# A change to a kernel

A Trainium2 kernel in raw Bass. Each change is traced through the code before it is run; then its result is given, and at the end why.

## The inputs

The reference program's inputs, by name, type and shape:

~~~text
x: float32 [1, 512, 512]
ctx_1024: float32 [1, 8192, 512]
itok_BxS_0_4095: int32 [1, 512]
itok_BxS2_1_4095: int32 [1, 8192]
L0_xattn_W_q: float32 [512, 512]
L0_xattn_b_q: float32 [512]
L0_xattn_W_kv: float32 [512, 1024]
L0_xattn_b_kv: float32 [1024]
L0_xattn_W_o: float32 [512, 512]
L0_xattn_b_o: float32 [512]
L0_attn_w_qkv: float32 [512, 1536]
L0_attn_w_o: float32 [512, 512]
L0_attn_log_scale: float32 [16]
L0_ffn_router_w: float32 [32, 512]
L0_ffn_router_bias: float32 [32]
L0_ffn_gate_w: float32 [32, 128, 512]
L0_ffn_up_w: float32 [32, 128, 512]
L0_ffn_down_w: float32 [32, 512, 128]
L0_ffn_sgate_w: float32 [512, 512]
L0_ffn_sup_w: float32 [512, 512]
L0_ffn_sdown_w: float32 [512, 512]
~~~

## The kernel

This version passes the check below. Parts that the changes do not touch are left out, as marked.

~~~python
import itertools
import math
from contextlib import ExitStack
import concourse.bass as bass
from concourse import mybir
F32 = mybir.dt.float32
F32R = mybir.dt.float32r
I32 = mybir.dt.int32
ALU = mybir.AluOpType
ACT = mybir.ActivationFunctionType
AX = mybir.AxisListType.X
T = 512
D = 512
NKEY = 8192
NCH = 16
NE = 36
SCALE = 1.0 / math.sqrt(32.0)
EPS = 1e-5
# ... lines 19 to 26 stand in the diff
    def __init__(self, e, sem):
        self.e, self.sem, self.n, self.seen = e, sem, 0, {}
    def wait(self, *marks):
        for m in marks:
            if m is None:
                continue
            if isinstance(m, list):
                self.wait(*m)
                continue
            sem, value = m
            if self.seen.get(id(sem), 0) < value:
                self.e.wait_ge(sem, value)
                self.seen[id(sem)] = value
    def sig(self, ins):
        self.n += 1
        ins.then_inc(self.sem, 1)
        return (self.sem, self.n)
    def last(self):
        return (self.sem, self.n) if self.n else None
class Lane:
    def __init__(self, sem):
        self.sem, self.n = sem, 0
    def dma(self, q, out, in_):
        out, in_ = (a.bitcast(F32) if a.dtype == F32R else a for a in (out, in_))
        q.e.dma_start(out, in_).then_inc(self.sem, 16)
        self.n += 16
        return (self.sem, self.n)
def build(nc, A, out):
    top = ExitStack()
    with top:
        def sem(name):
            return top.enter_context(nc.semaphore(name))
        PE = Engine(nc.tensor, sem("pe_done"))
        DV = Engine(nc.vector, sem("dve_done"))
        AC = Engine(nc.scalar, sem("act_done"))
        PL = Engine(nc.gpsimd, sem("pool_done"))
        SP = Engine(nc.sync, sem("sp_done"))
        lanes = []
        def lane(name):
            lanes.append(Lane(sem(name)))
            return lanes[-1]
# ... lines 68 to 76 left out
        def split(src, hi, lo, ready, free=None, lo_engine=None):
            AC.wait(ready, free)
            m = AC.sig(nc.scalar.copy(hi, src))
            x = lo_engine or DV
            x.wait(ready, free, m)
            return x.sig(x.e.tensor_tensor(lo, src, hi.bitcast(F32), ALU.subtract))
        def mm3(o, lh, ll, rh, rl, nk, first=True, last=True, between=None):
            for k in range(nk):
                for i, (a_, b_) in enumerate(((lh, rh), (lh, rl), (ll, rh))):
# ... lines 86 to 90 left out
        kscr = nc.dram_tensor("kscr", (4, NCH, 2, 128, 512), F32, kind="Internal").ap()
        vscr = nc.dram_tensor("vscr", (4, NCH, 128, 512), F32, kind="Internal").ap()
        cscr = nc.dram_tensor("cscr", (8, 2, 2, 16, 2, 512), F32, kind="Internal").ap()
        qscr = nc.dram_tensor("qscr", (4, 128, 4, 512), F32, kind="Internal").ap()
        wscr = nc.dram_tensor("wscr", (NE, 512), F32, kind="Internal").ap()
        PS = top.enter_context(nc.psum_tensor("PS", [128, 8, 512], F32))
        base, sbp = stack()
        ident = sbp("ident", [128, 128])
        cst = sbp("cst", [128, 48])
        ones = sbp("ones", [128, 32])
        X = sbp("X", [128, 4, 512])
        st6 = sbp("st6", [128, 4, 6])
        mv = sbp("mv", [128, 4, 2])
        rstd = sbp("rstd", [128, 4])
        epst = sbp("epst", [128, 1])
        hpi = sbp("hpi", [128, 1])
        ex = sbp("ex", [128, 4])
        l_c = lane("l_const")
        l_a = lane("l_a")
        l_b = lane("l_b")
        l_w = lane("l_w")
        t_const = l_c.dma(SP, ident[:, :], A["c_ident"])
        t_const = l_c.dma(SP, cst[:, :], A["cst"])
# ... lines 114 to 121 stand in the diff
        def normalize(src, xn, t, ready):
            DV.wait(ready)
            m = DV.sig(nc.vector.bn_stats(st6[:, t, :], src[:, t, :]))
            DV.wait(m)
            m = DV.sig(nc.vector.bn_aggr(mv[:, t, :], st6[:, t, :]))
            AC.wait(m, t_eps)
            m = AC.sig(nc.scalar.activation(rstd[:, t:t + 1], mv[:, t, 1:2], ACT.Sqrt, bias=epst[:, 0:1]))
            DV.wait(m)
            m = DV.sig(nc.vector.reciprocal(rstd[:, t:t + 1], rstd[:, t:t + 1]))
            DV.wait(m)
            return DV.sig(nc.vector.tensor_scalar(xn[:, t, :], src[:, t, :], mv[:, t, 0:1], rstd[:, t:t + 1],
                                                  ALU.subtract, ALU.mult))
        def transpose_tile(xn, hT, lT, t, ready):
            PE.wait(ready, t_const)
            for c in range(4):
                ins = nc.tensor.transpose(PS[:, 4 + t, c * 128:(c + 1) * 128], xn[:, t, c * 128:(c + 1) * 128], ident[:, :])
            cols = slice(t * 128, (t + 1) * 128)
            return split(PS[:, 4 + t, :].rearrange("p (c n) -> p c n", c=4), hT[:, :, cols], lT[:, :, cols], PE.sig(ins))
        def transpose_split(blk, hT, lT, ready, free=None):
            PE.wait(ready, t_const, free)
# ... lines 142 to 147 left out
            for c in range(4):
                done.append(split(PS[:, c, :], hT[:, c, :], lT[:, c, :], tr[c], free))
# ... lines 150 to 152 left out
        R = [sbc(f"R{i}", [128, 4, 512], F32R) for i in range(4)]
        cs2 = sbc("cs2", [128, 2, 4, 512])
        two, sbt = stack()
        Wh = sbt("Wh", [128, 4, 1024], F32R)
        Wl = sbt("Wl", [128, 4, 1024], F32R)
        khd = [sbt(f"khd{i}", [128, 4, 768], F32R) for i in range(2)]
        kh = [x_[:, :, 0:512] for x_ in khd]
        kl = sbt("kl", [128, 4, 512], F32R)
        qe = sbt("qe", [128, 4, 512])
        nmT = sbt("nmT", [128, 512], F32R)
        s1, sb1 = stack()
        mpart = sb1("mpart", [128, 16, 4, NCH])
        qh = sb1("qh", [128, 4, 512], F32R)
        ql = sb1("ql", [128, 4, 512], F32R)
        rel = [sb1(f"rel{i}", [128, 2, 2, 256]) for i in range(2)]
        l_q = lane("l_q")
        def write_parts(q, ln, parts, first=0):
            for i, p_ in enumerate(parts):
                m_ = ln.dma(q, qscr[first + i], p_[:, :, :])
            return m_
        def Qs(p_, ix, cols=slice(0, 512)):
            x_ = (Wh, Wl)[ix // 8]
            o_ = ix % 8 * 512
            return x_[p_, o_ // 1024, o_ % 1024 + cols.start:o_ % 1024 + cols.stop]
        s1b, sbx = stack()
        y = [sbx(f"y{i}", [128, 4, 512]) for i in range(1)]
        yh, yl = R[0:2], R[2:4]
        kr = [sbx(f"kr{i}", [128, 4, 512]) for i in range(2)]
        ks, vo = sbx("ks", [128, 4, 512]), [sbx("vo", [128, 4, 512])]
        cs = [sbx(f"cs{i}", [128, 2, 512]) for i in range(2)]
# ... lines 183 to 190 stand in the diff
        l_t = [lane(f"l_table{i}") for i in range(2)]
        wkv_ = A["wkv"].rearrange("(k p) n -> p k n", p=128)
        def load_input(c):
            return l_y.dma(SP, y[0][:, :, :], A["y"][c].rearrange("p (k n) -> p k n", k=4))
        for h in range(2):
# ... lines 196 to 209 stand in the diff
            t_bc = PE.sig(ins)
# ... lines 211 to 268 stand in the diff
                          lambda k: xh[:, k, :], lambda k: xl[:, k, :], 4)
                m_ = PE.sig(ins)
                AC.wait(m_)
                ev.append(AC.sig(nc.scalar.activation(qe[:, g, :], o, ACT.Identity, bias=cst[:, 8 + g:9 + g])))
                if g == 0:
                    ev_sign.append(AC.sig(nc.scalar.activation(sinq, sinv[:, 1024:1536], ACT.Copy, scale=cst[:, 20:21])))
            return m_
# ... lines 276 to 282 stand in the diff
            b_ = DV.sig(nc.vector.tensor_tensor(z, z, sinq, ALU.mult))
# ... lines 284 to 290 stand in the diff
            t_ql = DV.sig(nc.vector.tensor_tensor(ql[:, :, :], qe[:, :, :], qh[:, :, :].bitcast(F32), ALU.subtract))
            SP.wait(qhm[3], t_ql)
            qout.append(write_parts(SP, l_q, (qh, ql)))
        qout = []
        l_cs = [lane(f"l_cs{i}") for i in range(2)]
        l_ko = [lane(f"l_ko{i}") for i in range(2)]
        l_lo = lane("l_lo")
        l_vo = lane("l_vo")
        yin, yhm, ylm, csm = {}, {}, {}, {}
        k_use, kh_out, kl_out, v_out, khm, khd_m, kl_m = {}, {}, {}, {}, {}, {}, {}
        kev, ropes = {}, {}
        halves = [(i + 16) % 32 for i in range(32)]
        maxfree, cycle, half = [None] * 3, [0], {}
        bank = [0, [None, None]]
        slot, events = [0], {}
        def at_slot(n, fn, *a_):
            events.setdefault(n, []).append((fn, a_))
# ... lines 308 to 311 left out
        def load_y(c):
            if c < NCH:
                SP.wait(yhm.get(c - 1), ylm.get(c - 1))
                yin[c] = load_input(c)
        def load_cs(c):
            if c < NCH:
                SP.wait(ropes.get((c - 2, 3)))
                for r in range(0, 128, 32):
                    csm[c] = l_cs[c % 2].dma(SP, cs[c % 2][r:r + 32, :, :],
                                             cscr[c // 2, c % 2].rearrange("s f t n -> (s f) t n"))
        def y_high(c, k):
            AC.wait(yin[c], k_use.get(c - 2))
            yhm[c] = AC.sig(nc.scalar.copy(yh[c % 2][:, k, :], y[0][:, k, :]))
        def y_low(c):
            E = PL if c > 1 else DV
            E.wait(yin[c], k_use.get(c - 2), yhm[c])
            ylm[c] = E.sig(E.e.tensor_tensor(yl[c % 2][:, :, :], y[0][:, :, :], yh[c % 2][:, :, :].bitcast(F32),
                                             ALU.subtract))
# ... lines 330 to 336 stand in the diff
            a = E.sig(E.e.tensor_tensor(x, x, ct[:, 0, :], ALU.mult))
            b_ = E.sig(E.e.tensor_tensor(z, z, ct[:, 1, :], ALU.mult))
            E.wait(a, b_)
            ropes[c, g] = E.sig(E.e.tensor_tensor(x, x, z, ALU.add))
            E.wait(ropes[c, g], max_last.get(c - 2))
            khd_m[c, g] = E.sig(E.e.tensor_tensor(khd[c % 2][:, g, 512:768], x[:, 0:256], x[:, 256:512], ALU.subtract))
            if g == 3:
                load_cs(c + 2)
        def key_high(c, g):
            x_ = khd[c % 2]
            AC.wait(ropes[c, g], max_last.get(c - 2), kh_out.get(c - 2))
            khm[c, g] = AC.sig(nc.scalar.copy(x_[:, g, 0:512], kr[c % 2][:, g, :]))
        def key_low(c):
            PL.wait(khm[c, 3], kl_out.get(c - 1), k_use[-1])
            kl_m[c] = PL.sig(nc.gpsimd.tensor_tensor(kl[:, :, :], kr[c % 2][:, :, :], kh[c % 2][:, :, :].bitcast(F32),
                                                     ALU.subtract))
            SP.wait(khm[c, 3])
            kh_out[c] = l_ko[c % 2].dma(SP, kscr[:, c, 0].rearrange("g p n -> p g n"), kh[c % 2][:, :, :])
            SP.wait(kl_m[c])
            kl_out[c] = l_lo.dma(SP, kscr[:, c, 1].rearrange("g p n -> p g n"), kl[:, :, :])
        def score_pairs(c, g, qp, which, left, right):
            for t in range(2):
                qt = 2 * qp + t
                for hd in range(4):
# ... lines 361 to 363 left out
                    ins = nc.tensor.matmul(o, qh[rows, g, qt * 128:(qt + 1) * 128], khd[c % 2][rows, g, keys],
# ... lines 365 to 370 left out
        def larger(c, g, qp, hp, i, b, *marks):
            DV.wait(*marks)
            for j in range(2):
                for t in range(2):
                    m = DV.sig(nc.vector.tensor_tensor_reduce(
                        out=rel[i][:, j, t, :], in0=PS[:, 2 * b + j, t * 256:(t + 1) * 256], in1=rel[i][:, j, t, :],
                        scale=1.0, scalar=NEG, op0=ALU.add, op1=ALU.max,
# ... lines 378 to 385 left out
        def maxima_2(c, i):
            g, qp = i // 2, i % 2
            r, t_r = half.pop((c, i))
            cycle[0] += 1
            PE.wait(maxfree[r[2]], t_r)
            max_last[c] = m = score_pairs(c, g, qp, 1, r[1], r[2])
            maxfree[r[2]] = t_l = relu(1, r[2], m)
            maxfree[r[1]] = larger(c, g, qp, 1, 0, r[1], m, t_r)
            maxfree[r[0]] = larger(c, g, qp, 0, 1, r[0], t_l)
# ... lines 395 to 401 stand in the diff
        l_nm = [lane(f"l_nm{g}") for g in range(4)]
        t_qst, t_nmg, t_qmx, nm_free = {}, {}, {}, {}
# ... lines 404 to 425 stand in the diff
            AC.wait(PE.sig(ins))
            nm_free[g] = m = AC.sig(nc.scalar.copy(nmT[32 * g:32 * g + 4, :], PS[0:4, 6, :]))
            SP.wait(m, k_use[NCH - 1], k_use[NCH - 2])
            for j, x_ in enumerate((Wh, Wl)):
                t_qmx[g] = l_nm[g].dma(SP, x_[96:97, :, :].rearrange("p a b -> p (a b)")
                                       .rearrange("p (h g n) -> p h g n", h=2, g=4)[:, :, g, :],
                                       nmT[32 * g + 2 * j:32 * g + 2 * j + 2, :])
        kin, vin, qk_use, pv_use = {}, {}, {}, {}
        def load_k(n):
            if n >= NB:
                return
            g, c = n // NCH, n % NCH
            i = n % 3
            SP.wait(pv_use.get(n - 3), qk_use.get(n - 3))
            for row, part in ((0, 0), (32, 0), (64, 1)):
# ... lines 441 to 462 stand in the diff
                for k, (u, m) in enumerate(((0, 9), (1, 4), (1, 9), (2, 4))):
                    at(8 * c + u + d, m - (7 if c == 14 else 0), y_high, c + 1, k)
                at(8 * c + 2 + d, 4 - (7 if c == 14 else 0), y_low, c + 1)
            for g in range(4):
# ... lines 467 to 476 stand in the diff
                    at_slot(m + 9, maxima_out, i // 2)
                    at_slot(m + 17, maxima_rows, i // 2)
        order = [(c, u) for c in range(NCH - 2) for u in range(8)]
        order += [(NCH - 2 + v % 2, 4 * h + u) for h in range(2) for v in range(2) for u in range(4)]
# ... lines 481 to 493 stand in the diff
                H, L = yh[c % 2], yl[c % 2]
                if u < 4:
                    ins = mm3(PS[:, 6 + b, :], lambda k: Wh[:, k, u * 128:(u + 1) * 128],
                              lambda k: Wl[:, k, u * 128:(u + 1) * 128], lambda k: H[:, k, :], lambda k: L[:, k, :], 4,
                              between=tick)
                else:
                    j = u - 4
                    ins = mm3(PS[:, 6 + b, :], lambda k: H[:, k, j * 128:(j + 1) * 128],
                              lambda k: L[:, k, j * 128:(j + 1) * 128], lambda k: Wh[:, k, 512:1024],
                              lambda k: Wl[:, k, 512:1024], 4, between=tick)
                m = PE.sig(ins)
# ... lines 505 to 511 stand in the diff
                else:
                    AC.wait(v_out.get(c - 1))
                    m = AC.sig(nc.scalar.copy(vo[0][:, :, (u - 4) * 128:(u - 3) * 128],
                                              PS[:, 6 + b, :].rearrange("p (g n) -> p g n", g=4)))
                bank[1][b] = m
                tick()
            if u == 7:
# ... lines 519 to 530 stand in the diff
        s2, sb2 = stack()
        P = [sb2(f"P{i}", [128, 4, 512]) for i in range(4)]
        acc = [[sb2(f"acc{g}{i}", [128, 4, 512]) for i in range(2)] for g in range(2)]
        rec = sb2("rec", [128, 512])
        pr2 = sb2("pr2", [128, 512])
        tm2 = sb2("tm2", [128, 512])
        n2 = sb2("n2", [128, 512])
        on = [sb2(f"on{i}", [128, 512]) for i in range(2)]
        t_k1 = [PL.sig(nc.gpsimd.memset(kp[i][96:97, :, :].bitcast(F32), 1.0)) for i in range(3)]
        t_pos = l_a.dma(SP, n2[:, :], A["c_pos"].to_broadcast([128, 512]))
        t_wo = l_w.dma(SP, acc[1][0][:, :, :], A["wo_x"].rearrange("(k p) n -> p k n", p=128))
        def angle_steps():
            ts, tt = nc.gpsimd.tensor_scalar, nc.gpsimd.tensor_tensor
            yield lambda: ts(pr2[:, :], n2[:, :], cst[:, 2:3], None, ALU.mult)
            for g in range(4):
                a = cs2[:, 1, g, :]
# ... lines 547 to 553 stand in the diff
        PL.wait(t_pos, t_ex)
        steps = angle_steps()
        def angle_step(after):
            for step in itertools.islice(steps, 1):
                PL.wait(PL.last(), after)
                PL.sig(step())
        spfree = [None, None, None]
        npair = 0
        Pfree, expm, accm = {}, {}, {}
# ... lines 563 to 569 stand in the diff
            return kt % 8 == 7
        def denominators(g):
            PE.wait(accm[64 * g + 62], accm[64 * g + 61])
            for i in range(2):
                for hd in range(4):
                    ins = nc.tensor.matmul(PS[32 * hd:32 * hd + 32, 7, :], ones[:, :], acc[g % 2][i][:, hd, :],
                                           start=False, stop=i == 1)
            accfree[g % 2] = final[g] = PE.sig(ins)
        def outputs(g):
            DV.wait(final[g])
            m_ = DV.sig(nc.vector.reciprocal(rec[:, :], DEN))
            DV.wait(m_, onm[g])
            free = m_
            o = on[g % 2]
            m_ = DV.sig(nc.vector.tensor_tensor(o[:, :], o[:, :], rec[:, :], ALU.mult))
            DV.wait(m_)
            m_ = DV.sig(nc.vector.tensor_scalar(o[:, :], o[:, :], cst[:, 16 + g:17 + g], None, ALU.add))
            DV.wait(m_)
            m_ = DV.sig(nc.vector.tensor_copy(R[0][:, g, :], o[:, :]))
            DV.wait(m_)
            return free, DV.sig(nc.vector.tensor_tensor(R[1][:, g, :], o[:, :], R[0][:, g, :].bitcast(F32), ALU.subtract))
        onm = {}
        def scores(p):
            s, pr = p // 2, p % 2
# ... lines 594 to 600 stand in the diff
                                       Qs(slice(0, 97), 4 * hd + g), start=True, stop=True)
            m = PE.sig(ins)
            if j == 3:
                qk_use[n] = m
            AC.wait(m, Pfree.get(s - 4), accm.get(s - 4))
            expm[s, pr] = spfree[b] = AC.sig(nc.scalar.activation(
                P[s % 4][:, 2 * pr:2 * pr + 2, :], PS[:, 2 * b:2 * b + 2, :], ACT.Exp, scale=SCALE))
        def add_up(s):
# ... lines 609 to 618 left out
            else:
                DV.wait(accm[before])
                accm[s] = DV.sig(nc.vector.tensor_tensor(a[:, :, :], a[:, :, :], P[s % 4][:, :, :], ALU.add))
        def values(z):
            n, j = z // 4, z % 4
            g, kt = z // 64, z % 64
            PE.wait(vin[n], expm[z, 0], expm[z, 1])
            if kt == 0:
                PE.wait(onm.get(g - 1))
            for hd in range(4):
                ins = nc.tensor.matmul(PS[32 * hd:32 * hd + 32, 6, :], vt[n % 3][:, j, 32 * hd:32 * hd + 32],
                                       P[z % 4][:, hd, :], start=kt == 0, stop=kt == 63)
            if kt == 63:
                m = PE.sig(ins)
                AC.wait(m)
                onm[g] = AC.sig(nc.scalar.copy(on[g % 2][:, :], O))
            if on_pe(kt):
                if kt == 7:
                    PE.wait(dfree)
                for hd in range(4):
                    ins = nc.tensor.matmul(PS[32 * hd:32 * hd + 32, 7, :], ones[:, :], P[z % 4][:, hd, :],
                                           start=kt == 7, stop=False)
            Pfree[z] = pv_use[n] = PE.sig(ins)
            if j == 3:
                load_k(n + 3)
        load_k(2)
        queue, turn = [], 0
        for p in range(2 * total):
            scores(p)
            if p % 2:
# ... lines 649 to 652 left out
                if p // 2 == 8:
                    t_wos = split(acc[1][0][:, :, :], R[2][:, :, :], R[3][:, :, :], t_wo, None, PL)
# ... lines 655 to 657 left out
            for _ in range(1 + (turn % 2 == 0)):
                if len(queue) > 2:
                    z = queue.pop(0)
                    values(z)
# ... lines 662 to 665 left out
        for z in queue:
            values(z)
        AC.wait(PL.last(), t_eps)
        m = AC.sig(nc.scalar.activation(cs2[:, 0, :, :], cs2[:, 1, :, :], ACT.Abs))
        t_sin = AC.sig(nc.scalar.activation(cs2[:, 1, :, :], cs2[:, 1, :, :], ACT.Sin, scale=cst[:, 20:21]))
        AC.wait(m)
        t_cs2 = AC.sig(nc.scalar.activation(cs2[:, 0, :, :], cs2[:, 0, :, :], ACT.Sin, scale=-1.0, bias=hpi[:, 0:1]))
        AC.sig(nc.scalar.activation(rstd[:, 0:1], epst[:, 0:1], ACT.Sqrt))
# ... lines 674 to 682 left out
        l_e = [lane(f"l_e{i}") for i in range(3)]
# ... lines 684 to 689 left out
        QK = [[sbq(f"QK{i}{w_}", [128, 4, 512], F32R) for w_ in "hl"] for i in range(2)]
        def project(extra, xn, hT, lT, between=None):
            if extra is not None:
                for qt in range(4):
                    m_ = DV.sig(nc.vector.tensor_tensor(X[:, qt, :], X[:, qt, :], extra, ALU.add))
                DV.wait(m_)
            norm, done = [], []
            for qt in range(6):
                if qt < 4:
# ... lines 699 to 702 left out
                    m_ = DV.sig(nc.vector.tensor_tensor(X[:, qt, :], X[:, qt, :], PS[:, qt, :], ALU.add))
                    norm.append(normalize(X, xn, qt, m_))
                if qt >= 4:
                    warm(6, 7)
                if qt >= 2:
                    done.append(transpose_tile(xn, hT, lT, qt - 2, norm[qt - 2]))
# ... lines 709 to 719 left out
        l_m = lane("l_m")
# ... lines 721 to 725 left out
        t = l_c.dma(SP, bo, A["b_o"].to_broadcast([128, 512]))
        DV.wait(t)
        t_mask = l_m.dma(SP, mask, A["c_mask"])
        l_w3 = [lane(f"l_w3{i}") for i in range(3)]
        t_w3 = [l_w3[p_].dma(SP, w3[p_][:, :, :], A["w_qkv"].rearrange("(k p) n -> p k n", p=128)[:, :, p_ * 512:(p_ + 1) * 512])
                for p_ in range(3)]
        def split_w3(p_, free=None):
            return split(w3[p_][:, :, :], w3h[p_][:, :, :], w3l[p_][:, :, :], t_w3[p_], free, PL)
# ... lines 734 to 738 left out
        AC.wait(t_const)
        AC.sig(nc.scalar.copy(idr[:, :], ident[:, :]))
        AC.sig(nc.scalar.activation(onr[:, :], ident[:, :], ACT.Identity, scale=0.0, bias=1.0))
        AC.wait(t_mask)
        t_mkr = AC.sig(nc.scalar.copy(mkr[:, :], mask))
        evs, hl2, rot, hi = {}, {}, {}, {}
        def rotate(part, g):
            x, y_ = qk[part][:, g, :], xsw[part][:, g, :]
            DV.wait(evs[part][g], t_xT, t_sin, t_cs2)
            a_ = DV.sig(nc.vector.stream_shuffle(y_, x, halves))
            DV.wait(a_)
            a_ = DV.sig(nc.vector.tensor_tensor(x, x, cs2[:, 0, g, :], ALU.mult))
            b_ = DV.sig(nc.vector.tensor_tensor(y_, y_, cs2[:, 1, g, :], ALU.mult))
            DV.wait(a_, b_)
            rot[part, g] = DV.sig(nc.vector.tensor_tensor(x, x, y_, ALU.add))
        def parts(part, g):
            AC.wait(rot[part, g])
            hi[part, g] = AC.sig(nc.scalar.copy(QK[part][0][:, g, :], qk[part][:, g, :]))
        def low_part(part, g):
            DV.wait(hi[part, g], rot[part, g])
            hl2[part, g] = DV.sig(nc.vector.tensor_tensor(QK[part][1][:, g, :], qk[part][:, g, :],
                                                          QK[part][0][:, g, :].bitcast(F32), ALU.subtract))
# ... lines 761 to 764 left out
        def row_maxima(g, qt, hp, b):
# ... lines 766 to 772 left out
            DV.wait(PE.sig(ins), t_nmt.get(g - 2), t_mxz)
# ... lines 774 to 782 left out
        for part in range(3):
            PE.wait(t_ws[part], t_xT)
            evs[part] = []
            for u in range(4):
                o = PS[:, (4 if part != 1 else 0) + u, :]
                if part == 2:
# ... lines 789 to 791 left out
                if part < 2:
                    ins = mm3(o, lambda k: w3h[part][:, k, u * 128:(u + 1) * 128],
                              lambda k: w3l[part][:, k, u * 128:(u + 1) * 128],
# ... lines 795 to 798 left out
                AC.wait(PE.sig(ins), t_ws[part])
                if part == 0:
                    ins = nc.scalar.mul(qk[0][:, u, :], o, SCALE)
                else:
                    ins = nc.scalar.copy((qk[1] if part == 1 else V2)[:, u, :], o)
                evs[part].append(AC.sig(ins))
                if part < 2:
                    rotate(part, u)
                    if u:
                        parts(part, u - 1)
                        low_part(part, u - 1)
                if part == 2:
                    between_values()
            if part < 2:
                parts(part, 3)
                low_part(part, 3)
        t_v = evs[2]
        SP.wait(hl2[0, 3])
        t_wo = l_w.dma(SP, qk[0][:, :, :], A["w_o"].rearrange("(k p) n -> p k n", p=128))
        l_r = lane("l_router")
        l_r.dma(SP, rw[:, :, :], A["router_w"].rearrange("(k p) n -> p k n", p=128))
        t_rw = l_r.dma(SP, rb[:, :], A["router_b"].to_broadcast([128, 32]))
        SP.wait(t_mkr, t_v)
        for e in range(3):
            l_e[e].dma(SP, W[e][:, :], A["w_e"][e])
# ... lines 824 to 829 left out
        def shifts(g):
# ... lines 831 to 835 left out
            AC.wait(t_nmt[g], st_use.get(g - 2))
            pairfree[b] = t_nmz[g] = AC.sig(nc.scalar.copy(nmz[g % 2][:, :], PS[:, 2 * b, :]))
        pfree, ex2, bursts = {}, {}, []
        def scores(g, j):
# ... lines 840 to 845 left out
            for i, (kp_, qp_) in enumerate(((0, 0), (1, 0), (0, 1))):
# ... lines 847 to 851 left out
            for hd in range(4):
                ins = nc.tensor.matmul(o[hd][:, 0:128], idr[:, :], mkr[:, 128:256], start=False, stop=True)
                if hd % 2:
                    st_use[g] = m = PE.sig(ins)
                    b = bs[hd // 2]
                    AC.wait(m, pfree.get(n - 3))
                    pairfree[b] = ex2[n] = AC.sig(nc.scalar.activation(
                        Pt[n % 3][:, hd - 1:hd + 1, 0:w], PS[:, 2 * b:2 * b + 2, 0:w], ACT.Exp))
        t_at, oc_free, t_wos = {}, {}, []
        def values(n):
            g, j = bursts[n]
            w = 512 - 128 * j
            PE.wait(ex2[n], oc_free.get(g - 1), pairfree[3])
            for hd in range(4):
                nc.tensor.matmul(PS[rows[hd], 6, 128 * j:512], V2[:, j, 128 * g + 32 * hd:128 * g + 32 * hd + 32],
                                 Pt[n % 3][:, hd, 0:w], start=j == 0, stop=j == 3)
            for hd in range(4):
                ins = nc.tensor.matmul(PS[rows[hd], 7, 128 * j:512], ones[:, :], Pt[n % 3][:, hd, 0:w],
                                       start=j == 0, stop=j == 3)
            pfree[n] = m = PE.sig(ins)
            if j == 3:
                AC.wait(m, t_at.get(g - 2))
                c_ = AC.sig(nc.scalar.copy(oc[g % 2][:, :], PS[:, 6, :]))
                DV.wait(m)
                r_ = DV.sig(nc.vector.reciprocal(rc[g % 2][:, :], PS[:, 7, :]))
                oc_free[g] = [c_, r_]
                DV.wait(c_, r_)
                m = DV.sig(nc.vector.tensor_tensor(oc[g % 2][:, :], oc[g % 2][:, :], rc[g % 2][:, :], ALU.mult))
                t_at[g] = split(oc[g % 2][:, :], R[0][:, g, :], R[1][:, g, :], m)
        for i, x_ in enumerate(early):
            row_maxima(*x_, i % 4 if i < len(early) - 4 else i % 3)
        shifts(0)
        late = {g: [(g + 2, qt, hp) for qt in (0, 1, 2, 3) for hp in range(2)] for g in range(2)}
        for g in range(4):
            for j in range(4):
# ... lines 887 to 892 left out
                if n:
                    values(n - 1)
                if g < 2:
                    row_maxima(*late[g][2 * j + 1], 2)
                if g == 2:
                    t_wos.append(split(qk[0][:, j, :], R[2][:, j, :], R[3][:, j, :], t_wo, t_v, PL))
            if g == 2:
                t_rws = split(rw[:, :, :], rwh[:, :, :], rwl[:, :, :], t_rw)
        values(15)
        PE.wait(list(t_at.values()), t_wos)
# ... lines 903 to 920 left out
        hf_ = [sbm(f"hf{i}", [128, 512]) for i in range(2)]
        hh = [sbm(f"hh{i}", [128, 512], F32R) for i in range(2)]
        hl_ = [sbm(f"hl{i}", [128, 512], F32R) for i in range(2)]
        l_wb = [lane(f"l_wb{i}") for i in range(3)]
        win, wbin, es, dn, hm, sgm, um = {}, {}, {}, {}, {}, {}, {}
        def load_e(e):
            if e >= NE:
                return
            SP.wait(es.get(e - 3))
            win[e] = l_e[e % 3].dma(SP, W[e % 3][:, :], A["w_e"][e])
        def load_wb(e):
            if e >= NE:
                return
            SP.wait(hm.get(e - 3))
            wbin[e] = l_wb[e % 3].dma(SP, wb[e % 3][:, :], wscr[e:e + 1, :].to_broadcast([128, 512]))
        def split_e(e):
            if e < NE:
                es[e] = split(W[e % 3][:, :], Eh[e % 4][:, :], El[e % 4][:, :], win[e], dn.get(e - 4), PL)
# ... lines 939 to 946 left out
        m = AC.sig(nc.scalar.copy(lgT[:, :], PS[0:32, 0, :]))
# ... lines 948 to 953 left out
        for t in range(4):
            m = DV.sig(nc.vector.tensor_tensor(lg[:, t, :], PS[:, 1, t * 32:(t + 1) * 32], rb[:, :], ALU.add))
# ... lines 956 to 958 left out
        for t in range(4):
            m = AC.sig(nc.scalar.activation(sc[:, t, :], lg[:, t, :], ACT.Exp, bias=col[:, t, 0:1],
                                            accum_out=col[:, t, 1:2]))
        DV.wait(m)
        m = DV.sig(nc.vector.reciprocal(col[:, :, 2], col[:, :, 1]))
        DV.wait(m)
        for t in range(4):
            m = DV.sig(nc.vector.tensor_scalar(sc[:, t, :], sc[:, t, :], col[:, t, 2:3], None, ALU.mult))
# ... lines 967 to 970 left out
        m = DV.sig(nc.vector.tensor_reduce(col[:, :, 3], m8[:, :, 0:4], AX, ALU.add))
# ... lines 972 to 974 left out
        m = DV.sig(nc.vector.reciprocal(col[:, :, 1], col[:, :, 3]))
# ... lines 976 to 982 left out
        m = DV.sig(nc.vector.tensor_tensor(rp[:, :, :], rp[:, :, :], sc[:, :, :], ALU.mult))
        DV.wait(m)
        for t in range(4):
            m = DV.sig(nc.vector.tensor_scalar(rp[:, t, :], rp[:, t, :], col[:, t, 1:2], None, ALU.mult))
        t_rp = m
        def weights_out():
# ... lines 989 to 993 left out
            m = AC.sig(nc.scalar.copy(wT[0:32, :], PS[0:32, 0, :]))
            SP.wait(m)
            t_ws = l_c.dma(SP, wscr, wT[:, :])
            return t_ws
        PE.wait(t_xT)
        def weigh(e):
            x = hf_[e % 2][:, :]
            DV.wait(um[e], wbin[e])
            m_ = DV.sig(nc.vector.tensor_tensor(x, x, wb[e % 3][:, :], ALU.mult))
            hm[e] = split(x, hh[e % 2][:, :], hl_[e % 2][:, :], m_, dn.get(e - 2))
        for e in range(NE + 2):
            if e < NE:
# ... lines 1006 to 1010 left out
                for i in range(2):
                    PE.wait(um.get(e - 2))
# ... lines 1013 to 1022 left out
                AC.wait(marks[0], hm.get(e - 2))
                sgm[e] = AC.sig(nc.scalar.activation(sg[e % 2][:, :], G, ACT.Silu))
                DV.wait(sgm[e], marks[1], hm.get(e - 2))
                um[e] = DV.sig(nc.vector.tensor_tensor(hf_[e % 2][:, :], sg[e % 2][:, :], U, ALU.mult))
# ... lines 1027 to 1040 left out
        for t in range(4):
            m = DV.sig(nc.vector.tensor_tensor(X[:, t, :], X[:, t, :], PS[:, t, :], ALU.add))
        SP.wait(m)
        l_out = lane("l_out")
        t_out = l_out.dma(SP, out.rearrange("o (t p) d -> p (o t) d", p=128), X[:, :, :])
        SP.wait([(l.sem, l.n) for l in lanes if l.n])
# ... lines 1047 to 1051 left out
def kernel(**inputs):
# ... lines 1053 to 1056 left out
    I = {k: np.asarray(v) for k, v in inputs.items()}
# ... lines 1058 to 1060 left out
    ar["y"] = np.ascontiguousarray(I["ctx_1024"][0].reshape(NCH, 512, 4, 128).transpose(0, 3, 2, 1)).reshape(NCH, 128, 2048)
# ... lines 1062 to 1068 left out
    ar["wq"] = np.ascontiguousarray(I["L0_xattn_W_q"][:, perm_x])
# ... lines 1070 to 1079 left out
    cst = np.zeros((128, 48), f)
    cst[:, 0] = invf[p % 16]
    cst[:, 2] = inv2[p % 16]
    cst[:, 3] = invf[p % 16]
    cst[:, 20] = np.where(p % 32 < 16, -1.0, 1.0)
    for g in range(4):
        cst[:, 4 + g] = I["L0_attn_log_scale"][4 * g + p // 32]
        cst[:, 8 + g] = I["L0_xattn_b_q"][perm_x[128 * g + p]]
        cst[:, 12 + g] = I["L0_xattn_b_kv"][perm_x[128 * g + p]]
        cst[:, 16 + g] = I["L0_xattn_b_kv"][512 + 128 * g + p]
    ar["cst"] = cst
# ... lines 1091 to 1111 left out
    for name, a in ar.items():
        a = np.ascontiguousarray(a)
        feed["in_" + name] = a
        A[name] = nc.dram_tensor("in_" + name, a.shape, _mybir.dt.from_np(a.dtype), kind="ExternalInput").ap()
# ... lines 1116 to 1119 left out
~~~

## The check

Each version is built for the chip and then run in the instruction-level simulator with its race detector on. The run must end, and the outputs must be finite and agree with the reference within bounds. A version can fail by a data race, a semaphore race, a deadlock, NaN or inf, wrong values, a read of memory that it has not written, or a refusal by the build. The simulator fills memory that was never written with NaN and refuses most reads of bytes that still belong to an earlier tile. The race detector takes semaphore waits and drains, with what follows from them, as order. Queue order serves between TensorE's matmuls and transposes, except in the row-tile case below; on another engine it does not order a compute instruction's write after an earlier compute instruction's read, whatever the distance. It also counts as data races, when nothing orders them, two engines on one PSUM bank and 32-partition quadrant, reads included; two matmuls from different row tiles of one tiling mode into one bank and quadrant; and two Pool instructions in which different Q7 cores both read or both write the same 16 partitions, the cores being counted from each operand's start partition. A wait on an engine's compute instruction covers its earlier compute instructions. Most reads of SBUF or PSUM bytes last written under another tensor's name are refused, padding included.

## Change 1, to the kernel above

~~~diff
--- before.py
+++ after.py
@@ -19,8 +19,7 @@
 MAGIC = 12582912.0
 INV2PI = 0.15915494309189535
 P2A = 6.28125
-P2B = 0.0019350051879882812
-P2C = 3.019915981956753e-07
+P2B = 0.0019353071795864769
 HALF_PI = 1.5707963267948966
 NEG = -1.0e30
 class Engine:
@@ -114,8 +113,6 @@
         t_ones = DV.sig(nc.vector.memset(ones[:, :], 1.0))
         DV.sig(nc.vector.memset(hpi[:, :], HALF_PI))
         t_eps = DV.sig(nc.vector.memset(epst[:, :], EPS))
-        AC.wait(t_const)
-        t_ex = AC.sig(nc.scalar.activation(ex[:, :], cst[:, 4:8], ACT.Exp))
         def warm(n, bank):
             for i in range(n):
                 nc.tensor.matmul(PS[:, bank, 0:128], ident[:, :], ident[:, :], start=True, stop=True)
@@ -183,8 +180,8 @@
         ang, nn = [cs2[:, i, :, :].rearrange("p a b -> p (a b)")[:, 0:1536] for i in range(2)]
         cosv = sbx("cosv", [128, 1536])
         sinv = sbx("sinv", [128, 1536])
-        wq, wk, wv, xn, qsw = ks, vo[0], kr[1], qe, kr[1]
-        xh, xl, wqh, wql = yh[1], yl[1], kh[1], kl
+        wq, wk, wv, xn, qsw = ks, vo[0], kr[1], qe, cs2[:, 0, :, :]
+        xh, xl, wqh, wql = qh, ql, kh[1], kl
         posi, posf = nn[0:9, 0:1024].bitcast(I32), sinv[0:9, 0:1024]
         l_wv = lane("l_wv")
         l_y = lane("l_y")
@@ -196,14 +193,16 @@
             tp = l_b.dma(AC, posi[8:9, h * 512:(h + 1) * 512], A["pos_q"])
         tp = l_b.dma(AC, posi[0:8, :], A["pos_k"].rearrange("o (b n) -> (o b) n", b=8))
         t_sel = lane("l_sel").dma(AC, cosv[0:9, 0:256], A["c_sel"])
+        AC.wait(t_const)
+        t_ex = AC.sig(nc.scalar.activation(ex[:, :], cst[:, 4:8], ACT.Exp))
         t_y0 = load_input(0)
         t_wk = lane("l_wk").dma(SP, wk[:, :, :], wkv_[:, :, 0:512])
+        t_wv = l_wv.dma(SP, wv[:, :, :], wkv_[:, :, 512:1024])
         t_x = l_a.dma(SP, X[:, :, :], A["x"].rearrange("o (t p) d -> p (o t) d", p=128))
         t_wq = l_w.dma(SP, wq[:, :, :], A["wq"].rearrange("(k p) n -> p k n", p=128))
-        t_wv = l_wv.dma(SP, wv[:, :, :], wkv_[:, :, 512:1024])
         DV.wait(tp)
         m = DV.sig(nc.vector.tensor_copy(posf, posi))
-        PE.wait(m, t_sel)
+        PE.wait(m, t_sel, t_const)
         for i in range(3):
             ins = nc.tensor.matmul(PS[:, i, :], cosv[0:9, 128 * (i // 2):128 * (i // 2) + 128],
                                    posf[:, (i % 2) * 512:(i % 2) * 512 + 512], start=True, stop=True)
@@ -211,58 +210,70 @@
             DV.wait(t_bc, t_const)
             m = DV.sig(nc.vector.tensor_scalar(ang[:, i * 512:(i + 1) * 512], PS[:, i, :], cst[:, 0:1], None, ALU.mult))
         warm(24, 7)
-        DV.wait(m)
-        m = DV.sig(nc.vector.tensor_scalar(nn[:, :], ang[:, :], INV2PI, MAGIC, ALU.mult, ALU.add))
-        DV.wait(m)
-        m = DV.sig(nc.vector.tensor_scalar(nn[:, :], nn[:, :], MAGIC, None, ALU.subtract))
-        for part in (P2A, P2B, P2C):
-            DV.wait(m)
-            m = DV.sig(nc.vector.scalar_tensor_tensor(ang[:, :], nn[:, :], -part, ang[:, :], ALU.mult, ALU.add))
-        DV.wait(m)
-        t_ang = DV.sig(nc.vector.tensor_scalar(ang[:, :], ang[:, :], 3.1415925, -3.1415925, ALU.min, ALU.max))
         t_y0s = split(y[0][:, :, :], yh[0][:, :, :], yl[0][:, :, :], t_y0)
         SP.wait(t_y0s)
         t_y1 = load_input(1)
         t_wks = split(wk[:, :, :], Wh[:, :, 0:512], Wl[:, :, 0:512], t_wk)
-        AC.wait(t_ang, t_bc)
-        m = AC.sig(nc.scalar.activation(cosv[:, :], ang[:, :], ACT.Abs))
-        t_sin = AC.sig(nc.scalar.activation(sinv[:, :], ang[:, :], ACT.Sin))
-        AC.wait(m, t_eps)
-        AC.sig(nc.scalar.activation(cosv[:, :], cosv[:, :], ACT.Sin, scale=-1.0, bias=hpi[:, 0:1]))
-        AC.wait(t_sin)
-        t_cs = AC.sig(nc.scalar.mul(nn[:, 0:1024], sinv[:, 0:1024], -1.0))
+        AC.wait(t_wv)
+        m_wv = AC.sig(nc.scalar.copy(Wh[:, :, 512:1024], wv[:, :, :]))
+        DV.wait(m)
+        m = DV.sig(nc.vector.tensor_scalar(nn[:, :], ang[:, :], INV2PI, MAGIC, ALU.mult, ALU.add))
+        DV.wait(m)
+        m = DV.sig(nc.vector.tensor_scalar(nn[:, :], nn[:, :], MAGIC, None, ALU.subtract))
+        for part in (P2A, P2B):
+            DV.wait(m)
+            m = DV.sig(nc.vector.scalar_tensor_tensor(ang[:, :], nn[:, :], -part, ang[:, :], ALU.mult, ALU.add))
+        DV.wait(m)
+        t_ang = DV.sig(nc.vector.tensor_scalar(ang[:, :], ang[:, :], 3.1415925, -3.1415925, ALU.min, ALU.max))
         def store_tables(hf):
             for s in range(2):
                 for t, src in ((0, cosv), (1, nn if s == 0 else sinv)):
                     m_ = l_t[hf].dma(SP, cscr[:, hf, s, :, t, :], src[:, hf * 512:(hf + 1) * 512])
             return m_
-        SP.wait(t_cs)
-        t_cscr = [store_tables(0), None]
+        DV.wait(m_wv)
+        t_wvs = DV.sig(nc.vector.tensor_tensor(Wl[:, :, 512:1024], wv[:, :, :], Wh[:, :, 512:1024].bitcast(F32), ALU.subtract))
         DV.wait(t_x)
         for t in range(4):
             m = DV.sig(nc.vector.bn_stats(st6[:, t, :], X[:, t, :]))
             DV.wait(m)
-            m = DV.sig(nc.vector.bn_aggr(mv[:, t, :], st6[:, t, :]))
-        AC.wait(m, t_eps)
-        t_dev = AC.sig(nc.scalar.activation(rstd[:, :], mv[:, :, 1], ACT.Sqrt, bias=epst[:, 0:1]))
-        t_wqs = split(wq[:, :, :], wqh[:, :, :], wql[:, :, :], t_wq)
-        DV.wait(t_dev)
-        m = DV.sig(nc.vector.reciprocal(rstd[:, :], rstd[:, :]))
-        DV.wait(m)
-        for t in range(4):
-            t_n = DV.sig(nc.vector.tensor_scalar(xn[:, t, :], X[:, t, :], mv[:, t, 0:1], rstd[:, t:t + 1],
-                                                 ALU.subtract, ALU.mult))
+            t_st = DV.sig(nc.vector.bn_aggr(mv[:, t, :], st6[:, t, :]))
+        opening = {}
+        def sines():
+            AC.wait(t_ang, t_bc)
+            opening["abs"] = AC.sig(nc.scalar.activation(cosv[:, :], ang[:, :], ACT.Abs))
+            opening["sin"] = AC.sig(nc.scalar.activation(sinv[:, :], ang[:, :], ACT.Sin))
+        def cosines():
+            AC.wait(opening["abs"], t_eps)
+            AC.sig(nc.scalar.activation(cosv[:, :], cosv[:, :], ACT.Sin, scale=-1.0, bias=hpi[:, 0:1]))
+            AC.wait(opening["sin"])
+            opening["tables"] = AC.sig(nc.scalar.mul(nn[:, 0:1024], sinv[:, 0:1024], -1.0))
+            SP.wait(opening["tables"])
+            for hf in range(2):
+                m_ = store_tables(hf)
+                SP.wait(m_)
+                load_cs(hf)
+        def layer_norm():
+            AC.wait(t_st, t_eps)
+            m_ = AC.sig(nc.scalar.activation(rstd[:, :], mv[:, :, 1], ACT.Sqrt, bias=epst[:, 0:1]))
+            DV.wait(m_)
+            m_ = DV.sig(nc.vector.reciprocal(rstd[:, :], rstd[:, :]))
+            DV.wait(m_)
+            for t in range(4):
+                m_ = DV.sig(nc.vector.tensor_scalar(xn[:, t, :], X[:, t, :], mv[:, t, 0:1], rstd[:, t:t + 1],
+                                                    ALU.subtract, ALU.mult))
+            opening["xn"] = m_
+            opening["wq"] = split(wq[:, :, :], wqh[:, :, :], wql[:, :, :], t_wq)
         cosq, sinq = cosv[:, 1024:1536], nn[:, 1024:1536]
         ev, t_q = [], []
         def query_input():
-            PE.wait(t_n)
+            PE.wait(opening["xn"])
             for t in range(4):
                 for c in range(4):
                     ins = nc.tensor.transpose(PS[:, t, c * 128:(c + 1) * 128], xn[:, t, c * 128:(c + 1) * 128], ident[:, :])
                 cols = slice(t * 128, (t + 1) * 128)
                 t_q.append(split(PS[:, t, :].rearrange("p (c n) -> p c n", c=4), xh[:, :, cols], xl[:, :, cols], PE.sig(ins)))
         def project_queries():
-            PE.wait(t_q, t_wqs)
+            PE.wait(t_q, opening["wq"])
             for g in range(4):
                 o = PS[:, (4, 5, 0, 1)[g], :]
                 ins = mm3(o, lambda k: wqh[:, k, g * 128:(g + 1) * 128], lambda k: wql[:, k, g * 128:(g + 1) * 128],
@@ -276,7 +287,7 @@
         ev_sign, qrot, qhm = [], {}, {}
         def rotate_query(g):
             z, x_ = qsw[:, g, :], qe[:, g, :]
-            DV.wait(ev[g], ev_sign, t_wvs)
+            DV.wait(ev[g], ev_sign, opening["tables"])
             m_ = DV.sig(nc.vector.stream_shuffle(z, x_, halves))
             DV.wait(m_)
             a = DV.sig(nc.vector.tensor_tensor(x_, x_, cosq, ALU.mult))
@@ -284,7 +295,7 @@
             DV.wait(a, b_)
             qrot[g] = DV.sig(nc.vector.tensor_tensor(x_, x_, z, ALU.add))
         def query_high(g):
-            AC.wait(qrot[g])
+            AC.wait(qrot[g], k_use[-1])
             qhm[g] = AC.sig(nc.scalar.copy(qh[:, g, :], qe[:, g, :]))
         def query_low():
             DV.wait(qhm[3], qrot[3])
@@ -330,7 +341,7 @@
             load_y(c + 1)
         def rope(c, g):
             x, z, ct = kr[c % 2][:, g, :], ks[:, g, :], cs[c % 2]
-            DV.wait(kev[c][g], t_wqs, ropes.get((c - 1, g)))
+            DV.wait(kev[c][g], opening["wq"], ropes.get((c - 1, g)))
             m = DV.sig(nc.vector.stream_shuffle(z, x, halves))
             E = PL if c else DV
             E.wait(m, csm[c])
@@ -395,7 +406,7 @@
         max_last = {}
         kp = [kh[0], kl, kh[1]]
         vt = [qe[:, i, :].rearrange("p (j n) -> p j n", j=4) for i in range(3)]
-        l_qs = [lane(f"l_qs{i}") for i in range(2)]
+        l_qs = [lane(f"l_qs{i}") for i in range(4)]
         l_k = [lane(f"l_k{i}") for i in range(3)]
         l_v = [lane(f"l_v{i}") for i in range(3)]
         NB = 4 * NCH
@@ -404,22 +415,17 @@
         def hot(n):
             for _ in range(n):
                 nc.tensor.matmul(PS[:, 7, :], qh[:, 0, 0:128], qh[:, 0, :], start=True, stop=True)
-        def load_queries():
+        def load_queries(g):
             SP.wait(k_use[NCH - 1], k_use[NCH - 2], qout)
             for i, w_ in enumerate((0, 1, 0)):
                 for j, x_ in enumerate((Wh, Wl)):
-                    t_qst[j] = l_qs[j].dma(SP, x_[32 * i:32 * i + 32, :, :].rearrange("p a b -> p (a b)")
-                                           .rearrange("p (h m) -> p h m", h=2),
-                                           qscr[w_].rearrange("(j h p) g n -> p j h (g n)", j=2, h=2)[:, j])
+                    t_qst[g] = l_qs[g].dma(SP, x_[32 * i:32 * i + 32, :, :].rearrange("p a b -> p (a b)")
+                                           .rearrange("p (h g n) -> p h g n", h=2, g=4)[:, :, g, :],
+                                           qscr[w_].rearrange("(j h p) g n -> p j h g n", j=2, h=2)[:, j, :, g, :])
         def maxima_out(g):
             DV.wait(DV.last())
             t_nmg[g] = DV.sig(nc.vector.tensor_reduce(nm[:, g:16:4, :], mpart[:, g:16:4, :, :], AX, ALU.max, negate=True))
         def maxima_rows(g):
-            if g == 3:
-                SP.wait(max_last[NCH - 2], kh_out[NCH - 2], v_out[NCH - 1], qout)
-                load_k(0)
-                SP.wait(kh_out[NCH - 1], kl_out[NCH - 1])
-                load_k(1)
             PE.wait(t_nmg[g], bank[1][0], nm_free.get(g - 1))
             for qt in range(4):
                 ins = nc.tensor.transpose(PS[0:4, 6, qt * 128:(qt + 1) * 128], nm[:, g:16:4, qt], ident[:, :])
@@ -441,22 +447,21 @@
                 kin[n] = l_k[i].dma(SP, kp[i][row:row + 32, :, :], kscr[g, c, part].rearrange("(h p) n -> p h n", h=4))
             vin[n] = l_v[i].dma(SP, vt[i], vscr[g, c].rearrange("p (j n) -> p j n", j=4))
         yin[1], yhm[0], ylm[0] = t_y1, t_y0s, t_y0s
-        SP.wait(t_cscr[0])
-        load_cs(0)
-        t_cscr[1] = store_tables(1)
-        SP.wait(t_cscr[1])
-        load_cs(1)
         PE.wait(t_wks)
         def at(u, m, fn, *a_):
             at_slot(12 * u + m, fn, *a_)
         def first_key(c):
             return 8 * c - (4 if c == NCH - 1 else 0)
-        for g, u in enumerate((4, 5, 6, 8)):
-            at(u, 0, rope, 0, g)
-            at(u, 1, rotate_query, g)
-            at(u + 1, 4, key_high, 0, g)
-            at(u + 1, 8, query_high, g)
-        at(11, 0, query_low)
+        at(1, 0, sines)
+        at(2, 0, cosines)
+        at(3, 0, layer_norm)
+        for g, (r, q, h) in enumerate((((6, 1), (8, 1), (8, 4)), ((7, 0), (8, 2), (9, 6)),
+                                       ((9, 0), (9, 1), (11, 4)), ((10, 0), (10, 1), (13, 4)))):
+            at(*r, rope, 0, g)
+            at(*q, rotate_query, g)
+            at(*h, key_high, 0, g)
+            at(h[0], h[1] + 3, query_high, g)
+        at(14, 0, query_low)
         for c in range(NCH):
             if c + 1 < NCH:
                 d = 0 if c else 4
@@ -467,10 +472,10 @@
                 if c:
                     at(first_key(c) + g + 1, 10, rope, c, g)
                     at(first_key(c) + g + 5, 4, key_high, c, g)
-            at(first_key(c) + 8 + {0: 2, 14: 1, 15: 1}.get(c, 0), 5, key_low, c)
+            at(first_key(c) + 8 + {0: 5, 14: 1, 15: 1}.get(c, 0), 5, key_low, c)
             for i in range(8):
                 n = 8 * c + i
-                m = max(12 * (6 + n), 12 * 8 + 11 * n) - 2 * max(0, n - 8 * 14)
+                m = max(12 * (6 + n), 12 * 9 + 11 * n) - int(3.5 * max(0, n - 8 * 14))
                 at_slot(m + 2, maxima_1, c, i)
                 at_slot(m + 7, maxima_2, c, i)
                 if c == NCH - 1 and i % 2:
@@ -481,13 +486,13 @@
         for c, u in order:
             kev.setdefault(c, [])
             if True:
-                if c == 0 and u == 3:
+                if c == 0 and u == 4:
+                    PE.wait(t_wvs)
+                if c == 0 and u == 6:
                     query_input()
-                    t_wvs = split(wv[:, :, :], Wh[:, :, 512:1024], Wl[:, :, 512:1024], t_wv)
-                if c == 0 and u == 4:
+                if c == 1 and u == 0:
                     k_use[-1] = project_queries()
                     maxfree[0], maxfree[2] = ev[3], ev[1]
-                    PE.wait(t_wvs)
                 b = bank[0] % 2
                 bank[0] += 1
                 PE.wait(yhm[c], ylm[c], bank[1][b])
@@ -505,7 +510,7 @@
                 k_use[c] = m
                 AC.wait(m)
                 if u < 4:
-                    AC.wait(kl_m.get(c - 2), list(qrot.values()) if c == 1 else None)
+                    AC.wait(kl_m.get(c - 2))
                     m = AC.sig(nc.scalar.activation(kr[c % 2][:, u, :], PS[:, 6 + b, :], ACT.Identity,
                                                     bias=cst[:, 12 + u:13 + u]))
                     kev[c].append(m)
@@ -519,12 +524,19 @@
                 SP.wait(m)
                 v_out[c] = l_vo.dma(SP, vscr[:, c].rearrange("g p n -> p g n"), vo[0][:, :, :])
                 if c == NCH - 1:
-                    load_queries()
+                    load_queries(0)
+                    SP.wait(max_last[NCH - 2], kh_out[NCH - 2], v_out[NCH - 1])
+                    load_k(0)
+                    SP.wait(kh_out[NCH - 1], kl_out[NCH - 1])
+                    load_k(1)
+                    for g in range(1, 4):
+                        load_queries(g)
         PE.wait(bank[1][1])
         while events:
             tick()
             if slot[0] % 3 == 0:
                 hot(1)
+        AC.sig(nc.scalar.activation(rstd[:, 0:1], epst[:, 0:1], ACT.Exp))
         barrier(l_qs + l_k + l_v + l_nm)
         s1b.close()
         s1.close()
@@ -547,7 +559,7 @@
                 yield lambda: ts(a, pr2[:, :], ex[:, g:g + 1], None, ALU.mult)
                 yield lambda: ts(n2[:, :], a, INV2PI, MAGIC, ALU.mult, ALU.add)
                 yield lambda: ts(n2[:, :], n2[:, :], MAGIC, None, ALU.subtract)
-                for part in (P2A, P2B, P2C):
+                for part in (P2A, P2B):
                     yield lambda: ts(tm2[:, :], n2[:, :], part, None, ALU.mult)
                     yield lambda: tt(a, a, tm2[:, :], ALU.subtract)
                 yield lambda: ts(a, a, 3.1415925, -3.1415925, ALU.min, ALU.max)
@@ -563,7 +575,7 @@
         O, DEN = PS[:, 6, :], PS[:, 7, :]
         dfree = None
         total = NB * 4
-        PE.wait(list(t_qst.values()), t_k1, t_ones)
+        PE.wait(t_k1, t_ones)
         accfree = [None, None]
         final = {}
         def on_pe(kt):
@@ -594,7 +606,7 @@
             n, j = s // 4, s % 4
             g = s // 64
             b = p % 3
-            PE.wait(kin[n], spfree[b], t_qmx[g])
+            PE.wait(kin[n], spfree[b], t_qst[g], t_qmx[g])
             for i in range(2):
                 hd = 2 * pr + i
                 ins = nc.tensor.matmul(PS[:, 2 * b + i, :], kp[n % 3][0:97, hd, j * 128:(j + 1) * 128],
~~~

### Trace

1. Hunks in order.
 - Constants: P2B absorbs P2C. The early `t_ex` moves down.
 - Aliases: `qsw` becomes `cs2[:, 0]`; `xh, xl` become `qh, ql`.
 - Opening: `t_wv` loads earlier, PE also waits `t_const`, and the wv split moves up (Wh/Wl columns 512:1024).
 - The sine, cosine and layer-norm work becomes closures placed in slots, with results in `opening`.
 - `rotate_query`, `query_high`, `rope`: waits change.
 - `l_qs` has four lanes, and `load_queries(g)` writes one g slice of Wh/Wl rows 0:96.
 - `maxima_rows` loses the g == 3 loads.
 - Slots: `key_low(0)` moves to unit 13. The maxima slot is `max(12 * (6 + n), 12 * 9 + 11 * n) - int(3.5 * max(0, n - 8 * 14))`.
 - `query_input` moves to unit 6 and `project_queries` to unit 8. The `qrot` wait before kr[1] goes.
 - Tail: loads after unit 127, an extra Exp, and the score wait on `t_qst[g]`.

2. Constants. 0.0019350051879882812 + 3.02e-7 = 0.00193530718, the new P2B. The product is less exact for large n, yet the difference is one rounding of a small term. No fault is shown.

3. Is `qsw` in `cs2[:, 0]` safe against `ang`? The last readers of ang are Abs and Sin on ScalarE. `rotate_query` waits `opening["tables"]`, a later ScalarE mark that covers both. `sinq` lies in `cs2[:, 1]`, so the two do not overlap.

4. `xh, xl = qh, ql`: does `query_high` overwrite operands still being read? `AC.wait(qrot[g], k_use[-1])` holds qh until the projection is done. `query_low` waits `qhm[3]`, which follows that wait, so ql is held too. `xn = qe` is overwritten by `ev` only after projection matmuls that follow the transposes on PE.

5. kr[1] without the `qrot` wait. Its old content is now only wv, read by the `m_wv` copy and by `t_wvs`. PE waits `t_wvs` before unit 4, and ScalarE's write in unit 8 waits on a PE mark after that. Ordered. ks (wq) is held by `DV.wait(kev[c][g], opening["wq"], ...)`. kh[1] and kl (wqh, wql) are rewritten after `k_use[-1]`: by ScalarE after `query_high`, and by Pool with its own wait.

6. Names before use. `sines` sits at 12, `cosines` at 24, `layer_norm` at 36; `query_input` is at unit 6 (slot 72) and `project_queries` at unit 8 (96). rope(0,0) is at 73, rotate_query(0) at 97, query_high(0) at 103. First maxima: n=0 gives m=108, slot 110; `khm[0,0]` is at 100. n=6 gives m=174, slot 176; `qhm[3]` is at 163. All exist. PSUM pairs 0 and 2 are guarded by ev[3] and ev[1], and pair 1 by `t_q`.

7. Table stores: `SP.wait(opening["tables"])`, then store, wait and `load_cs(hf)` for each half. cscr is therefore written before it is read, and csm[0] exists before slot 73.

8. End of the schedule. The units are order[0..127], with 12 slots each (`at` uses `12 * u + m`), ending at slot 1535. The body of `tick` is left out. `at(u, 0, ...)` and the 12 matmuls of mm3 imply that slot 12u+i runs after matmul i, with slot 12u+11 at the `tick()` after evacuation. Units 112–115 are c=14 keys, 116–119 c=15 keys, 120–123 c=14 values, 124–127 c=15 values. `b = bank[0] % 2`, so even units use bank 6 and odd units bank 7.

9. When does `maxima_rows` run? For c=15, i=1, n=121: max(1524, 1439) = 1524.
 - Old: 1524 − 18 = 1506, and m+17 = 1523. This is the last slot of unit 126, after its evacuation set `bank[1][0]`. Unit 127 uses bank 7, so bank 6 has no further projection user.
 - New: 1524 − 31 = 1493, and m+17 = 1510, which is slot 10 of unit 125.
 
 What keeps bank 6 safe there? `PE.wait(t_nmg[g], bank[1][0], nm_free.get(g - 1))` covers unit 124's evacuation, so the transposes into `PS[0:4, 6, ...]` are in order. Then `nm_free[g] = m = AC.sig(nc.scalar.copy(nmT[...], PS[0:4, 6, :]))` reads bank 6 on ScalarE.

10. Unit 126 follows at slot 1512 with b = 0. It runs `PE.wait(yhm[c], ylm[c], bank[1][b])`, where `bank[1][0]` is still unit 124's evacuation; `maxima_rows` never stores `nm_free[0]` there. yhm[15] and ylm[15] are old. Could another PE wait between 1510 and 1512 cover the copy? The neighbouring maxima are n=122 (m=1501: slots 1503 and 1508) and n=123 (m=1510: maxima_1 at 1512, after unit 126's first matmul). None falls between. Unit 126's first matmul writes bank 6, quadrants 0–3, while ScalarE's copy of partitions 0:4 of that bank is unordered with it. The Trainium skill's PSUM page says that two engines on one bank and quadrant at once collide and the hardware does not arbitrate. The new value could also overwrite the row maxima before they are copied.

11. The next row step, g=1: n=123, 1548 − 38 = 1510, +17 = 1527, slot 3 of unit 127. (The old 1526 + 17 = 1543 fell after all units.) Its DMA waits `SP.wait(m, k_use[NCH - 1], k_use[NCH - 2])`, where `k_use[15]` is unit 126's mark and m covers only unit 127's matmuls 0–3. It writes Wh and Wl row 96 at flat columns h·2048 + 512..1023, which for h=1 is a=2, b=512:1024. Unit 127 reads `Wh[:, k, 512:1024]` at k=2 in matmuls 6–8, which come later. No wait separates them: a second race, on SBUF. For g=0 the written columns are b=0:512, last read by key units that ended at 119, so g=0 is clean on that side.

12. Other places. `khd` for c=15 is written from slot 1414, after maxima_2(13,7) at 1411. key_high(15,0) at 1456 precedes its maxima at 1486. `load_queries(g)` runs after unit 127, with final `k_use` marks; row and column slices match qscr's `(j h p)` split. `t_qst[g]` is waited in `scores`. The tail Exp on rstd stands before the barrier, after the layer norm has used rstd.

13. Weighing. The opening rearrangement closes. The steeper slope 3.5 brings `maxima_rows` into the still-running projection units. The bank 6 conflict between ScalarE's nmT copy and unit 126's matmuls is met first and rests on no wait at all; the Wh/Wl row 96 overwrite during unit 127 comes next. The forecast is a data race, with wrong values only as its possible consequence.

Verdict before the run: it fails with a data race (chance of passing: 5 in 100).

### Result

The version failed with a data race.

~~~text
PsumBankConflict: PSUM bank conflict (core 0): Activation READ(PS) and the earlier PE WRITE(PS) both use PSUM bank 6, partitions 0-31, and nothing orders them: the earlier instruction is PE instruction #3589 and engine Activation is only synchronized with PE instructions through #3574.
Prior Instruction I-7724 :  PE Matmult out=[dt.float32@PS_set+3072:[[4096, 128], [1, 512]]] in=[dt.float32r@Wh_set+1536:[[4096, 128], [1, 512]], dt.float32r@R3_set+768:[[2048, 128], [1, 128]]] start_tensor_calc=False stop_tensor_calc=False tile_size=(128, 128) tile_position=(0, 0) 
Current Instruction I-7699 : ACT TensorCopy wait:S[pe_done]>=383 out=[dt.float32r@nmT_set:[[512, 4], [1, 512]]] in=[dt.float32@PS_set+3072:[[4096, 4], [1, 512]]]  update:S[act_done]++1
~~~

## Trying a fix

Step 10 found this. The current instruction is `maxima_rows(0)`'s nmT copy, synchronized through PE #3574; prior #3589 is unit 126, k=1, third product (Wh+1536, R3+768): 1+8+6 matmuls later. Flooring the row slots at 1536 puts both row steps after every projection.

~~~diff
--- before.py
+++ after.py
@@ -481,5 +481,5 @@
                 if c == NCH - 1 and i % 2:
                     at_slot(m + 9, maxima_out, i // 2)
-                    at_slot(m + 17, maxima_rows, i // 2)
+                    at_slot(max(m + 17, 96 * NCH), maxima_rows, i // 2)
         order = [(c, u) for c in range(NCH - 2) for u in range(8)]
         order += [(NCH - 2 + v % 2, 4 * h + u) for h in range(2) for v in range(2) for u in range(4)]
~~~

Row steps 0 and 1 now run at slot 1536, in list order; 2 and 3 stay at 1544 and 1561. By then `bank[1][0]` is unit 126's evacuation and `k_use[15]` is unit 127's mark, which closes the bank 6 conflict and the row 96 race. The negated maxima are ready at 1502 and 1519. The left-out `tick` and a fault hidden in the rearranged opening are the remaining risks, both modest. Chance of passing: 85 in 100.

The patched version passed the check.

The pass shows that the reported race is gone and that the checker finds no other; the patched version was not run on a chip. The patch cures the fault and keeps the 3.5 slope. It gives up the overlap of row steps 0 and 1 with units 125 to 127; step 0 even runs later than its old slot 1523. The "8" in "1+8+6" counts printed loops of `score_pairs`, but its place there rests on the left-out `tick` and `maxima_1`.

## Why change 1 failed

The deciding rule, in the message and on the Trainium skill's PSUM page: two engines on one bank and quadrant need an order. Before the change only the slot protected the copy: 1523 closed unit 126, and unit 127 uses bank 7. That page measures collisions returning wrong data, so a chip is exposed too; not run there.

The trace in hindsight. Step 10 decided it, from step 9's slot 1510; both recount correctly. Steps 8 to 10 inferred the slot grid without the body of `tick`, which is left out; the message agrees that the copy's transposes came before unit 126's sixth matmul. The second fault, in step 11, is in no message, so it remains likely. The patched version does not have it: g = 1 moves to 1536, where `k_use[NCH - 1]` is unit 127's mark. The pass leaves step 12's tail and the opening moves unfaulted under the checker.

To carry over. When a schedule formula pulls a step earlier, recompute its slot against the last user of the PSUM bank it borrows, and check that the next user of that bank and quadrant on another engine, if there is one, is ordered after the borrower's reader, directly or through a chain of waits.
